# Rescheduling of the GpSimd slot scatters and paired accumulations, and of the TensorE edge sums, within the node step

A Trainium2 kernel in raw Bass, reviewed for correctness before it was run.

## The reference

~~~python
import numpy as np
import jax
import jax.numpy as jnp
def _softmax(x, axis=-1):
    return jax.nn.softmax(x, axis=axis)
def _gelu(x):
    return jax.nn.gelu(x, approximate=True)
def _silu(x):
    return jax.nn.silu(x)
def _sigmoid(x):
    return jax.nn.sigmoid(x)
def _layernorm(x, axis=-1, eps=1e-05):
    m = jnp.mean(x, axis=axis, keepdims=True)
    v = jnp.var(x, axis=axis, keepdims=True)
    return (x - m) / jnp.sqrt(v + eps)
def _scatter_add(tgt, idx, src, axis=0):
    return tgt.at[idx].add(src)
def _segment_sum(src, seg, n):
    return jax.ops.segment_sum(src, seg, n)
kernel_name = 'mk_gps_d1_gnn_r8_6ba634'
def setup_inputs(seed: int=0):
    np.random.seed(seed)
    _w = jnp.asarray
    def _rec_inputs():
        import jax
        import jax.numpy as jnp
        _gk = jax.random.key(seed)
        x = -0.0003713 + 1 * jax.random.normal(jax.random.fold_in(_gk, 1), (6250, 256), jnp.float32)
        src = jax.random.randint(jax.random.fold_in(_gk, 2), (200000,), 0, 6250, jnp.int32)
        dst = jnp.minimum((6250 * jax.random.uniform(jax.random.fold_in(_gk, 3), (200000,)) ** 2.0).astype(jnp.int32), 49999)
        _o = jnp.argsort(dst, stable=True)
        src = src[_o]
        dst = dst[_o]
        return (x, src, dst)
    x, src, dst = _rec_inputs()
    def _L0_gnn_setup():
        import jax, jax.numpy as jnp
        import numpy as np
        N_NODES = 6250
        D = 256
        N_EDGES = 37500
        key = jax.random.key(seed)
        ks = jax.random.split(key, 6)
        s = 1.0 / np.sqrt(D)
        x = jax.random.normal(ks[0], (N_NODES, D), dtype=jnp.float32)
        edge_index = jax.random.randint(ks[1], (2, N_EDGES), 0, N_NODES, dtype=jnp.int64)
        W_l = jax.random.normal(ks[2], (D, D), dtype=jnp.float32) * s
        b_l = jnp.zeros((D,), dtype=jnp.float32)
        W_r = jax.random.normal(ks[3], (D, D), dtype=jnp.float32) * s
        W_ln = jax.random.normal(ks[4], (D, D), dtype=jnp.float32) * s
        return {'x': x, 'edge_index': edge_index, 'W_l': W_l, 'b_l': b_l, 'W_r': W_r, 'W_ln': W_ln}
    _L0_gnn_all = _L0_gnn_setup()
    _L0_gnn_in = {k: v for k, v in _L0_gnn_all.items() if k in ('W_l', 'b_l', 'W_r', 'W_ln')}
    del _L0_gnn_all
    def _L0_mix_setup():
        import jax, jax.numpy as jnp
        import numpy as np
        MIDC = 256
        HEADS = 8
        HEADC = MIDC // HEADS
        EPS = 1e-05
        def _ln(x, gamma, beta):
            mu = jnp.mean(x, axis=-1, keepdims=True)
            var = jnp.var(x, axis=-1, keepdims=True)
            return (x - mu) * jax.lax.rsqrt(var + EPS) * gamma + beta
        key = jax.random.key(seed)
        ks = jax.random.split(key, 8)
        B, HW, C = (8, 512, MIDC)
        s = 1.0 / np.sqrt(C)
        return {'x': jax.random.normal(ks[0], (B, HW, C), jnp.float32), 'w_qkv': jax.random.normal(ks[1], (C, 3 * C), jnp.float32) * s, 'b_qkv': jnp.zeros((3 * C,), jnp.float32), 'kln_g': jnp.ones((HEADC,), jnp.float32), 'kln_b': jnp.zeros((HEADC,), jnp.float32), 'vln_g': jnp.ones((HEADC,), jnp.float32), 'vln_b': jnp.zeros((HEADC,), jnp.float32), 'w1': jax.random.normal(ks[2], (C, C), jnp.float32) * s, 'b1': jnp.zeros((C,), jnp.float32), 'w2': jax.random.normal(ks[3], (C, C), jnp.float32) * s, 'b2': jnp.zeros((C,), jnp.float32)}
    _L0_mix_all = _L0_mix_setup()
    _L0_mix_in = {k: v for k, v in _L0_mix_all.items() if k in ('w_qkv', 'b_qkv', 'kln_g', 'kln_b', 'vln_g', 'vln_b', 'w1', 'b1', 'w2', 'b2')}
    del _L0_mix_all
    def _L0_ffn_setup():
        import jax, jax.numpy as jnp
        import numpy as np
        B, S, D, F, E, K = (8, 256, 256, 1024, 8, 2)
        key = jax.random.key(seed)
        ks = jax.random.split(key, 10)
        s = 0.02
        return {'x': jax.random.normal(ks[0], (B, S, D), dtype=jnp.float32), 'Wr': jax.random.normal(ks[1], (D, E), dtype=jnp.float32) * s, 'W1s': jax.random.normal(ks[2], (D, F), dtype=jnp.float32) * s, 'b1s': jnp.zeros((F,), dtype=jnp.float32), 'W2s': jax.random.normal(ks[3], (F, D), dtype=jnp.float32) * s, 'b2s': jnp.zeros((D,), dtype=jnp.float32), 'W1p': jax.random.normal(ks[4], (E, D, F), dtype=jnp.float32) * s, 'b1p': jnp.zeros((E, F), dtype=jnp.float32), 'W2p': jax.random.normal(ks[5], (E, F, D), dtype=jnp.float32) * s, 'b2p': jnp.zeros((E, D), dtype=jnp.float32)}
    _L0_ffn_all = _L0_ffn_setup()
    _L0_ffn_in = {k: v for k, v in _L0_ffn_all.items() if k in ('Wr', 'W1s', 'b1s', 'W2s', 'b2s', 'W1p', 'b1p', 'W2p', 'b2p')}
    del _L0_ffn_all
    return {'x': x, 'src': src, 'dst': dst, 'L0_gnn_W_l': _L0_gnn_in['W_l'], 'L0_gnn_b_l': _L0_gnn_in['b_l'], 'L0_gnn_W_r': _L0_gnn_in['W_r'], 'L0_gnn_W_ln': _L0_gnn_in['W_ln'], 'L0_mix_w_qkv': _L0_mix_in['w_qkv'], 'L0_mix_b_qkv': _L0_mix_in['b_qkv'], 'L0_mix_kln_g': _L0_mix_in['kln_g'], 'L0_mix_kln_b': _L0_mix_in['kln_b'], 'L0_mix_vln_g': _L0_mix_in['vln_g'], 'L0_mix_vln_b': _L0_mix_in['vln_b'], 'L0_mix_w1': _L0_mix_in['w1'], 'L0_mix_b1': _L0_mix_in['b1'], 'L0_mix_w2': _L0_mix_in['w2'], 'L0_mix_b2': _L0_mix_in['b2'], 'L0_ffn_Wr': _L0_ffn_in['Wr'], 'L0_ffn_W1s': _L0_ffn_in['W1s'], 'L0_ffn_b1s': _L0_ffn_in['b1s'], 'L0_ffn_W2s': _L0_ffn_in['W2s'], 'L0_ffn_b2s': _L0_ffn_in['b2s'], 'L0_ffn_W1p': _L0_ffn_in['W1p'], 'L0_ffn_b1p': _L0_ffn_in['b1p'], 'L0_ffn_W2p': _L0_ffn_in['W2p'], 'L0_ffn_b2p': _L0_ffn_in['b2p']}
def reference(x, src, dst, L0_gnn_W_l, L0_gnn_b_l, L0_gnn_W_r, L0_gnn_W_ln, L0_mix_w_qkv, L0_mix_b_qkv, L0_mix_kln_g, L0_mix_kln_b, L0_mix_vln_g, L0_mix_vln_b, L0_mix_w1, L0_mix_b1, L0_mix_w2, L0_mix_b2, L0_ffn_Wr, L0_ffn_W1s, L0_ffn_b1s, L0_ffn_W2s, L0_ffn_b2s, L0_ffn_W1p, L0_ffn_b1p, L0_ffn_W2p, L0_ffn_b2p):
    import jax
    import jax.numpy as jnp
    def _L0_gnn_ref(x, edge_index, W_l, b_l, W_r, W_ln):
        import jax, jax.numpy as jnp
        import numpy as np
        N_NODES = 6250
        D = 256
        N_EDGES = 37500
        n = x.shape[0]
        src = edge_index[0]
        dst = edge_index[1]
        msg_sum = jax.ops.segment_sum(x[src], dst, num_segments=n)
        cnt = jax.ops.segment_sum(jnp.ones_like(dst, dtype=x.dtype), dst, num_segments=n)
        mean = msg_sum / jnp.maximum(cnt, 1.0)[:, None]
        sage = mean @ W_l.T + b_l + x @ W_r.T
        out = jax.nn.relu(sage)
        out = out @ W_ln.T
        out = out + x
        return jax.nn.relu(out)
    def _L0_mix_ref(x, w_qkv, b_qkv, kln_g, kln_b, vln_g, vln_b, w1, b1, w2, b2):
        import jax, jax.numpy as jnp
        import numpy as np
        MIDC = 256
        HEADS = 8
        HEADC = MIDC // HEADS
        EPS = 1e-05
        def _ln(x, gamma, beta):
            mu = jnp.mean(x, axis=-1, keepdims=True)
            var = jnp.var(x, axis=-1, keepdims=True)
            return (x - mu) * jax.lax.rsqrt(var + EPS) * gamma + beta
        B, HW, C = x.shape
        bias = x
        qkv = (x @ w_qkv + b_qkv).reshape(B, HW, HEADS, 3 * HEADC)
        qkv = qkv.transpose(0, 2, 1, 3)
        q, k, v = jnp.split(qkv, 3, axis=-1)
        k = _ln(k, kln_g, kln_b)
        v = _ln(v, vln_g, vln_b)
        kv = jnp.einsum('bhnd,bhne->bhde', k, v) / HW
        out = jnp.einsum('bhnd,bhde->bhne', q, kv)
        out = out.transpose(0, 2, 1, 3).reshape(B, HW, C)
        ret = out + bias
        h = jax.nn.gelu(ret @ w1 + b1, approximate=False)
        return h @ w2 + b2 + bias
    def _L0_ffn_ref(x, Wr, W1s, b1s, W2s, b2s, W1p, b1p, W2p, b2p):
        import jax, jax.numpy as jnp
        import numpy as np
        B, S, D, F, E, K = (8, 256, 256, 1024, 8, 2)
        gelu = lambda t: jax.nn.gelu(t, approximate=False)
        shared = gelu(x @ W1s + b1s) @ W2s + b2s
        rw = jax.nn.softmax(x @ Wr, axis=-1)
        topw, topi = jax.lax.top_k(rw, K)
        topw = topw / jnp.sum(topw, axis=-1, keepdims=True)
        mask = jnp.sum(jax.nn.one_hot(topi, E, dtype=topw.dtype) * topw[..., None], axis=-2)
        h = gelu(jnp.einsum('bsd,edf->bsef', x, W1p) + b1p)
        priv = jnp.einsum('bsef,efd->bsed', h, W2p) + b2p
        routed = jnp.einsum('bsed,bse->bsd', priv, mask)
        return shared + routed
    edge_index = jnp.stack([src, dst])
    xn = _layernorm(x, axis=-1)
    x = x + _L0_gnn_ref(xn, edge_index, L0_gnn_W_l, L0_gnn_b_l, L0_gnn_W_r, L0_gnn_W_ln) + _L0_mix_ref(xn[None], L0_mix_w_qkv, L0_mix_b_qkv, L0_mix_kln_g, L0_mix_kln_b, L0_mix_vln_g, L0_mix_vln_b, L0_mix_w1, L0_mix_b1, L0_mix_w2, L0_mix_b2)[0]
    x = x + _L0_ffn_ref(_layernorm(x, axis=-1)[None], L0_ffn_Wr, L0_ffn_W1s, L0_ffn_b1s, L0_ffn_W2s, L0_ffn_b2s, L0_ffn_W1p, L0_ffn_b1p, L0_ffn_W2p, L0_ffn_b2p)[0]
    return x
_drawn_inputs = setup_inputs
def setup_inputs(seed=0):
    import zlib
    import numpy as np
    out = dict(_drawn_inputs(seed))
    spreads = {'L0_gnn_b_l': (0.0, 0.393),
     'L0_mix_b_qkv': (0.0, 0.322),
     'L0_mix_kln_g': (1.0, 0.6),
     'L0_mix_kln_b': (0.0, 0.534),
     'L0_mix_vln_g': (1.0, 0.6),
     'L0_mix_vln_b': (0.0, 0.479),
     'L0_mix_b1': (0.0, 0.318),
     'L0_mix_b2': (0.0, 0.1),
     'L0_ffn_b1s': (0.0, 0.665),
     'L0_ffn_b2s': (0.0, 0.1),
     'L0_ffn_b1p': (0.0, 0.8),
     'L0_ffn_b2p': (0.0, 0.299)}
    factors = {}
    for name, (base, spread) in spreads.items():
        noise = np.random.default_rng([zlib.crc32(name.encode()), seed]).standard_normal(out[name].shape)
        drawn = base * np.exp(spread * noise) if base else spread * noise
        out[name] = jnp.asarray(drawn.astype(out[name].dtype))
    for name, factor in factors.items():
        out[name] = (out[name] * factor).astype(out[name].dtype)
    return out
~~~

## The kernel before

This version passed the check below.

Parts that the change does not touch are left out, as marked.

~~~python
import concourse.bass as bass
from concourse import mybir
from contextlib import ExitStack
F32 = mybir.dt.float32
I16 = mybir.dt.int16
I32 = mybir.dt.int32
U32 = mybir.dt.uint32
ALU = mybir.AluOpType
ACT = mybir.ActivationFunctionType
AX = mybir.AxisListType.X
RMAX = bass.bass_isa.ReduceOp.max
IND = bass.IndirectOffsetOnAxis
ds = bass.ds
P = 128
NODES, D = 6250, 256
EDGES = 200000
NT = -(-NODES // P)
NP = NT * P
KD = D // P
U = 7
RING = 4
KT = 7
KI = -(-NT // KT)
NKV = NT
SLOT = ((0, 1), (2, 3), (4, 5), (6,))
assert KI * KT == NT
NI = -(-EDGES // (P * U * RING))
NG = NI * RING
HEADS, HC = 8, 32
NH2 = 2 * HEADS
F = 1024
KF = F // P
E, TOPK = 8, 2
AHEAD = 2
PADROWS = NP + P
AREA = NP + P
SLOTS = E * AREA + P
BOTH = 2 * P
LAG = -(-(E * (BOTH - 1) + 1) // (TOPK * P))
PICK = LAG + 2
FIRST = PICK + 1
PAIRS = NT + 1 - FIRST
REST = NT * TOPK - 2 * PAIRS
STEPS = (REST * P + E * (P - 1)) // P
STEPS += STEPS % 2
EPS = 1e-5
XCH = 7
RW = D + 2
def node_steps(eng, p_r, begin, step, plain):
    touched = eng.alloc_register("touched")
    eng.reg_mov(p_r, 0)
    def both(edges):
        with eng.If_lt(p_r, 1):
            step(0, edges, second=False)
        with eng.Else():
            step(eng.snap(p_r, min_val=1, max_val=NT - 1), edges)
        eng.reg_add(p_r, p_r, 1)
    with eng.Fori(KI, NI) as it:
        edges = begin(it)
        eng.reg_mov(touched, edges[1])
        with eng.If_lt(p_r, touched):
            both(edges)
        with eng.Else():
            plain(edges)
    p = eng.snap(p_r, min_val=0, max_val=NT - 1)
    with eng.Fori(p, NT):
        both(None)
    step(NT, None, first=False)
class Word:
    def __init__(self, eng, row, most, name="word"):
        self.eng, self.row, self.most = eng, row, most
        self.word = eng.alloc_register(name)
    def look_up(self, it):
        self.eng.reg_mov(self.word, self.eng.value_load(self.row[:, ds(NI - it, 1)], min_val=0, max_val=self.most))
    def now(self):
        return self.eng.snap(self.word, min_val=0, max_val=self.most)
class Own:
    def __init__(self, eng, sem, ready):
        self.eng, self.sem, self.ready = eng, sem, ready
        self.done = eng.alloc_register("own_done")
        eng.reg_mov(self.done, 0)
    def step(self, ins, constant_wait=False):
        ins.then_inc(self.sem, 1)
        self.eng.reg_add(self.done, self.done, 1)
        if constant_wait:
            self.eng.wait_ge(*self.ready)
        self.eng.wait_ge(self.sem, self.done)
def gps_layer(nc, x, idx, dst, wl, bl, wr, wln, wkv, bkv, wq, bq, kvg, kvb, w1, b1, w2, b2, wrt,
# ... lines 89 to 91 left out
    with ctx:
        def sb(name, shape, dt=F32):
            return ctx.enter_context(nc.sbuf_tensor(name, shape, dt))
        def pb(name, shape):
            return ctx.enter_context(nc.psum_tensor(name, shape, F32))
        def sem(name):
            return ctx.enter_context(nc.semaphore(name))
        xn_d = nc.dram_tensor("xn_d", [NKV * P, D], F32, kind="Internal").ap()
        slot_d = nc.dram_tensor("slot_d", [SLOTS, RW], F32, kind="Internal").ap()
# ... lines 101 to 152 left out
        NS = NG + 2
# ... lines 154 to 225 left out
        WIDE, SEVERAL = 2 ** RING, 4 ** RING
        names = """wts const dstin xin xn xnst aggz ext extr span own_dve
            idx0 idx1 idx2 idx3 oneh pass_ added xoneh xpass
            wk wkc kvt kvtc proj kvn sq ssq ve sd kvp kvs kvc kvcs kvm at atc bqk bqc m1 c1
            xr xnr mean tm tc sage mix1 relu g1 mix2 x2 ve2 sd2 xf xfp txf xfc lg h gl y o ost
            mx ex sel cnt pos pay sc tab
            pick taken rows rin rb dt dtc dh dgl dy dyg dw1 dw2
            bp w1p0 w1p1 w2p0 w2p1 pads tok0 tok1 bias0 bias1 xg0 xg1 yt ytc yh ygl yy yg0 yg1 scat""".split()
        S = {n: sem(f"s_{n}") for n in names}
# ... lines 235 to 252 left out
        WTS = 16 * len(loads)
        @block.sync
        def _(sp):
# ... lines 256 to 281 left out
            sp.dma_start(b2p_s, b2p.unsqueeze(0).to_broadcast([P, E, D])).then_inc(S["bp"], 16)
            e_r, o_r, picks = (sp.alloc_register(n) for n in ("expert", "first_row", "picks"))
            for r in (e_r, o_r, picks):
                sp.reg_mov(r, 0)
            unpicked, unpaired = sp.alloc_register("unpicked"), sp.alloc_register("unpaired")
            sp.reg_mov(unpicked, PICK - 1)
            sp.reg_mov(unpaired, FIRST - 1)
            def look_up_pick():
                sp.reg_add(picks, picks, 1)
                sp.wait_ge(S["const"], 3)
                sp.wait_ge(S["pick"], picks)
# ... lines 293 to 295 left out
            def load_pair(p):
# ... lines 297 to 309 left out
                sp.dma_start(w2p_s[0], w2p[ds(e, 1), :, :].squeeze(0).rearrange("(j p) d -> p j d", p=P)
                             ).then_inc(S["dw2"], 16)
            def step(p, edges, first=True, second=True):
                t, done = at_tile(p), p * -1 + NT
                if first:
# ... lines 315 to 317 left out
                if edges is not None:
                    plain(edges)
                if second and first:
                    if not isinstance(p, int):
                        with sp.If_lt(unpicked, p_r):
                            look_up_pick()
                            load_pair(p)
                if second:
                    sp.wait_ge(S["o"], p + 1)
                    sp.dma_start(rows(out, done), o_s[:, :]).then_inc(S["ost"], 16)
            rev_r = sp.alloc_register("next_rows")
            def plain(edges):
                rev = edges[0] * -1 + (NI - 1)
                sp.reg_mov(rev_r, sp.snap(rev - ((rev + 63) >> 6)))
# ... lines 332 to 337 left out
            word.look_up(KI)
            p_r = sp.alloc_register("tile")
            node_steps(sp, p_r, lambda it: (it, word.now() >> RING), step, plain)
            sp.wait_ge(S["tab"], 1)
            flag, turned = sp.alloc_register("flag"), sp.alloc_register("turned")
            def load_weights(h, s):
                e = sp.value_load(tabi_s[0:1, 0, ds(s, 1)], min_val=0, max_val=E - 1)
# ... lines 345 to 358 left out
            sp.wait_ge(S["pads"], 16 * (E + 1))
            for h in range(2):
                load_rows(h, h)
            sp.wait_ge(S["dh"], KF * (PAIRS + 1))
            sp.wait_ge(S["dy"], PAIRS + 1)
            for load in load_weights(1, 1):
                load()
            with sp.Fori(0, STEPS // 2) as it:
                for h in range(2):
                    s = 2 * it + h
                    o = sp.value_load(tabi_s[0:1, 1, ds(s + AHEAD, 1)], min_val=0, max_val=SLOTS - P)
                    same = sp.value_load(tabi_s[0:1, 2, ds(s + AHEAD, 1)], min_val=0, max_val=1)
                    sp.reg_mov(turned, sp.snap(s + 1))
                    sp.wait_ge(S[f"tok{h}"], it + 1)
                    sp.wait_ge(S["yt"], turned)
                    sp.dma_start(xg_s[h], slot_d[ds(o, P), :]).then_inc(S[f"xg{h}"], 16)
                    sp.reg_mov(flag, same)
                    with sp.If_lt(flag, 1):
                        first, second = load_weights(h, s + AHEAD)
                        sp.wait_ge(S["yh"], s * KF + KF)
                        first()
                        sp.wait_ge(S["yy"], s + 1)
                        second()
                    with sp.Else():
                        sp.wait_ge(S["yh"], s * KF + KF)
                        sp.dma_start(tick_s[h], w1p[0, 0:1, 0:KF]).then_inc(S[f"w1p{h}"], 16)
                        sp.dma_start(tick_s[2 + h], w1p[0, 0:1, 0:KF]).then_inc(S[f"w2p{h}"], 16)
            for h in range(2):
                sp.wait_ge(S[f"w1p{h}"], 16 * (STEPS // 2 + 1))
                sp.wait_ge(S[f"w2p{h}"], 16 * (STEPS // 2 + 1))
                sp.wait_ge(S[f"xg{h}"], 16 * (STEPS // 2 + 1))
        @block.gpsimd
        def _(pool):
            nc.gpsimd.memset(ones_s[:, :], 1.0).then_inc(S["const"], 1)
            nc.gpsimd.memset(eps_s[:, :], EPS)
            nc.gpsimd.memset(zero_s[:, :], 0.0).then_inc(S["const"], 1)
            for b in range(RING):
                last = nc.gpsimd.memset(ring[b][:, :, D:RW], 1.0)
            last.then_inc(S["const"], 1)
            pool.wait_ge(S["const"], 3)
            for i in (2, 3):
                pool.dma_start(out[NP + i * P // 4:NP + (i + 1) * P // 4, :], zero_s[0:P // 4, :]
                               ).then_inc(S["scat"], 16)
                pool.dma_start(slot_d[SLOTS - P + i:SLOTS - P + i + 1, 0:D], zero_s[0:1, :]).then_inc(S["sc"], 16)
            nc.gpsimd.memset(agg_s[:, :, :], 0.0).then_inc(S["aggz"], 1)
            pool.wait_ge(S["ext"], 1)
            nc.gpsimd.partition_all_reduce(extr_s[:, :], ext_s[:, :], P, RMAX).then_inc(S["extr"], 1)
            pool.wait_ge(S["xnst"], 16 * (NT // XCH))
            turn = pool.alloc_register("turn")
            turn16 = pool.alloc_register("turn16")
            group = pool.alloc_register("group")
            pool.reg_mov(group, 1)
            pool.reg_mov(turn16, 16)
            def gather_edges(b):
                pool.wait_ge(S["const"], 3)
                pool.wait_ge(S[f"idx{b}"], turn16)
                pool.wait_ge(S["pass_"], group)
                for u in range(U):
                    pool.indirect_dma_start(
                        out=ring[b][:, u, 0:D], out_offset=None, in_=xn_d,
                        in_offset=IND(ap=idx_s[b][:, u:u + 1], axis=0)).then_inc(s_row[b], 16)
                pool.reg_add(group, group, 1)
            def plain(edges):
                for b in range(RING):
                    gather_edges(b)
                pool.reg_add(turn16, turn16, 16)
            with pool.Fori(0, KI) as it:
                plain((it,))
            def next_edges(edges):
                word.look_up(edges[0] + 1)
                plain(edges)
            def scatter_slots():
                pool.wait_ge(S["const"], 3)
                pool.wait_ge(S["pay"], turn)
                for k in range(TOPK):
                    pool.indirect_dma_start(out=slot_d, out_offset=IND(ap=posi_s[:, k:k + 1], axis=0),
                                            in_=xfp_s[:, k, :], in_offset=None).then_inc(S["sc"], 16)
            def add_pair(h):
                pool.wait_ge(S["const"], 3)
                pool.wait_ge(S["dyg"], pairs)
                pool.wait_ge(S["scat"], pairs32)
                pool.wait_ge(S["ost"], stored)
                pool.indirect_dma_start(out=out, out_offset=IND(ap=stok2_s[:, h:h + 1], axis=0),
                                        in_=yg2_s[:, h, :], in_offset=None, compute_op=ALU.add).then_inc(S["scat"], 16)
            def step(p, edges, first=True, second=True):
                if edges is not None:
                    word.look_up(edges[0] + 1)
                for b in range(RING):
                    if edges is not None:
                        gather_edges(b)
                    if b == 1 and second:
                        with pool.If_lt(unpaired, turn):
                            pool.reg_add(pairs, pairs, 1)
                            pool.reg_add(stored, stored, 16)
                            add_pair(0)
                    if b == 2 and second:
                        with pool.If_lt(one, turn):
                            scatter_slots()
                        with pool.If_lt(unpaired, turn):
                            add_pair(1)
                            pool.reg_add(pairs32, pairs32, 32)
                if edges is not None:
                    pool.reg_add(turn16, turn16, 16)
                pool.reg_add(turn, turn, 1)
            pool.wait_ge(S["sc"], 32)
            pool.reg_mov(turn, 0)
            one = pool.alloc_register("one")
            pool.reg_mov(one, 1)
            pool.wait_ge(S["span"], 2)
            word = Word(pool, word_s[0:1, 0, :], WIDE * NT - 1)
            word.look_up(KI)
            unpaired, pairs, pairs32, stored = (pool.alloc_register(n) for n in ("unpaired", "pairs", "pairs32", "stored"))
            pool.reg_mov(unpaired, FIRST)
            pool.reg_mov(pairs, 1)
            pool.reg_mov(pairs32, 32)
            pool.reg_mov(stored, 16 * (FIRST - 2))
            p_r = pool.alloc_register("tile")
            node_steps(pool, p_r, lambda it: (it, word.now() >> RING), step, next_edges)
            scatter_slots()
            pool.wait_ge(S["ost"], 16 * NT + 16)
            pool.reg_add(pairs, pairs, 1)
            add_pair(0)
            pool.wait_ge(S["scat"], 32 * PAIRS + 16)
            add_pair(1)
            turn2 = pool.alloc_register("turn2")
            pool.reg_mov(turn2, 2)
            done16 = pool.alloc_register("done16")
            pool.reg_mov(done16, 32 * (PAIRS + 1))
            with pool.Fori(0, STEPS // 2) as it:
                for h in range(2):
                    pool.wait_ge(S["const"], 3)
                    pool.wait_ge(S[f"yg{h}"], turn2)
                    pool.wait_ge(S["scat"], done16)
                    pool.indirect_dma_start(out=out, out_offset=IND(ap=stok_s[h][:, 0:1], axis=0),
                                            in_=yg_s[h][:, :], in_offset=None, compute_op=ALU.add
                                            ).then_inc(S["scat"], 16)
                    pool.reg_add(done16, done16, 16)
                pool.reg_add(turn2, turn2, 1)
            pool.wait_ge(S["scat"], 32 * (PAIRS + 1) + 16 * STEPS)
        @block.scalar
        def _(act):
            with act.Fori(0, NT // XCH) as c:
                act.wait_ge(S["ve"], c + 1)
                nc.scalar.activation(sd_s[:, 0:XCH], ve_s[:, 0:XCH], ACT.Sqrt).then_inc(S["sd"], 1)
                act.wait_ge(S["xn"], c + 1)
                act.dma_start(xn_d[ds(c * (XCH * P), XCH * P), :].rearrange("(t p) d -> p t d", p=P),
                              x_s[:, ds(c * XCH, XCH), :]).then_inc(S["xnst"], 16)
            act.wait_ge(S["const"], 3)
            act.wait_ge(S["wts"], WTS)
            def copy_xt_kv(m):
                act.wait_ge(S["kvt"], m + 1)
                if m >= 2:
                    act.wait_ge(S["proj"], m - 1)
                nc.scalar.activation(xt_s[:, m % 2 * 2:m % 2 * 2 + 2, :], p_t[:, 0:2, :], ACT.Identity,
                                     bias=ones_s[:, 0:1]).then_inc(S["kvtc"], 1)
            def plus_one(m):
                act.wait_ge(S["kvn"], m + 1)
                if m >= 2:
                    act.wait_ge(S["kvs"], m - 1)
                nc.scalar.activation(kvp_s[m % 2].rearrange("p c s e -> p (c s e)"), kvn_s, ACT.Identity,
                                     scale=valid_s[:, m:m + 1], bias=valid_s[:, m:m + 1]).then_inc(S["kvp"], 1)
            copy_xt_kv(0)
            for m in range(NT):
                if m + 1 < NT:
                    copy_xt_kv(m + 1)
                if m:
                    plus_one(m - 1)
                act.wait_ge(S["proj"], m + 1)
                if m:
                    act.wait_ge(S["ssq"], m)
                nc.scalar.activation(sq_s, p_kv[m], ACT.Square).then_inc(S["sq"], 1)
                act.wait_ge(S["ssq"], m + 1)
                nc.scalar.activation(sd_s[:, :], ve_s[:, :], ACT.Sqrt, bias=eps_s[:, 0:1], scale=1.0 / HC
                                     ).then_inc(S["sd"], 1)
            plus_one(NT - 1)
            act.wait_ge(S["bqk"], 1)
            nc.scalar.activation(c_s[:, 0:2], p_h[1][:, 0, 0:2], ACT.Copy).then_inc(S["bqc"], 1)
            for n in ("tc", "relu", "g1"):
                act.sem_inc(S[n], 1)
            act.sem_inc(S["gl"], KF + 1)
            act.sem_inc(S["xfp"], 1)
            pairs, unpaired = act.alloc_register("pairs"), act.alloc_register("unpaired")
            act.reg_mov(pairs, 0)
            act.reg_mov(unpaired, FIRST - 1)
            def pair(between=None):
                act.reg_add(pairs, pairs, 1)
                k = act.snap(pairs, min_val=1, max_val=PAIRS)
                act.wait_ge(S["dt"], k + 1)
                nc.scalar.activation(xgt_s[:, :, :].rearrange("p k t -> p (k t)"), p_a[:, :, :].rearrange("p a b -> p (a b)"),
                                     ACT.Copy).then_inc(S["dtc"], 1)
                act.wait_ge(S["rb"], k)
                for j in range(KF):
                    if between is not None and j == KF // 2:
                        between()
                    act.wait_ge(S["dh"], k * KF + j + 1)
                    nc.scalar.activation(hid2_s[:, j, :], p_h[j % 2][:, 0:2, :].rearrange("p a b -> p (a b)"), ACT.Gelu,
                                         bias=b1_h[0][:, j:j + 1]).then_inc(S["dgl"], 1)
            def step(p, edges, first=True, second=True):
                def gelus(*js):
                    for j in js if second else ():
                        act.wait_ge(S["h"], p * KF + j + 1)
                        nc.scalar.activation(hid_s[:, j, :], p_h[(j + 1) % 2][:, 0, :], ACT.Gelu,
# ... lines 561 to 570 left out
                nc.scalar.activation(warm_s[:, :], zero_s[:, 0:1], ACT.Gelu)
                if second:
                    act.wait_ge(S["txf"], p)
                    act.wait_ge(S["y"], p)
# ... lines 575 to 577 left out
                    if not isinstance(p, int):
                        with act.If_lt(unpaired, p_r):
                            pair()
                    elif p >= FIRST:
# ... lines 582 to 600 left out
                gelus(5)
                if second and first:
                    keep_xf()
                gelus(6)
                if edges is not None:
                    word.look_up(edges[0] + 1)
                gelus(7)
                if second and first:
                    exps()
                if first:
# ... lines 611 to 614 left out
            word.look_up(KI)
            p_r = act.alloc_register("tile")
            node_steps(act, p_r, lambda it: (it, word.now() >> RING), step, lambda edges: word.look_up(edges[0] + 1))
            act.sem_inc(S["ygl"], 2)
# ... lines 619 to 633 left out
        def _(dve):
            V = nc.vector
            own = Own(dve, S["own_dve"], (S["const"], 3))
            for n in ("x2", "o", "pos", "pay", "yg0", "yg1", "rin", "taken", "dyg"):
                dve.sem_inc(S[n], 1)
            dve.wait_ge(S["dstin"], 16)
# ... lines 640 to 701 left out
            V.memset(word_s[:, :, 0:1], 0.0).then_inc(S["span"], 1)
            xq = dve.alloc_register("extra_dve")
            dve.reg_mov(xq, 1)
            dve.wait_ge(S["span"], 2)
# ... lines 706 to 713 left out
            def add(b, t):
                a = agg_s[:, ds(t, 1), :]
                return V.tensor_tensor(a, a, p_agg[b % 2].unsqueeze(1), ALU.add)
            wide = dve.alloc_register("wide_dve")
            several = [dve.alloc_register(f"several{i}") for i in range(2)]
            last_r = dve.alloc_register("last_tile")
            word = Word(dve, word_s[0:1, 1, :], SEVERAL * NT - 1)
            tiles = Word(dve, word_s[0:1, 2, :], 64 ** RING - 1, "last_tiles")
# ... lines 722 to 727 left out
            def extra(g, b, hi):
                lo = dve.value_load(span_s[0:1, ds(g + NS, 1)], min_val=0, max_val=NT - 1)
                with dve.Fori(lo, hi) as t:
# ... lines 731 to 734 left out
                    own.step(add(b, t))
                    dve.reg_add(xq, xq, 1)
            def prepare(edges, b, later=False):
                state(edges, b)
# ... lines 739 to 813 left out
            dve.reg_mov(several[0], lo)
            with dve.If_lt(several[0], last_r):
                extra(start, 0, hi)
            dve.reg_mov(several[0], 0)
# ... lines 818 to 844 left out
            own.step(V.tensor_copy(cur, base_s[0:1, :]), True)
            pairs, picks, e_next, e_now = (dve.alloc_register(n) for n in ("pairs", "picks", "expert_next", "expert_now"))
            unpicked, unpaired = dve.alloc_register("unpicked"), dve.alloc_register("unpaired")
            for r, v in ((pairs, 0), (picks, 0), (e_next, 0), (e_now, 0), (unpicked, PICK - 1), (unpaired, FIRST - 1)):
                dve.reg_mov(r, v)
            def pair_in():
                dve.reg_add(pairs, pairs, 1)
                dve.reg_mov(e_now, e_next)
                k = dve.snap(pairs, min_val=1, max_val=PAIRS)
# ... lines 854 to 864 left out
            def pick(p):
                dve.reg_add(picks, picks, 1)
                k = dve.snap(picks, min_val=1, max_val=PAIRS)
                dve.wait_ge(S["const"], 3)
# ... lines 869 to 961 left out
            def payload(p):
# ... lines 963 to 970 left out
                V.tensor_tensor(xfp_s[:, 1, D + 1:RW], rv_s[:, 5:6], rv_s[:, 1:2], ALU.mult
                                ).then_inc(S["pay"], 1)
            def gnn_mix(p):
                dve.wait_ge(S["xr"], 16 * p + 16)
# ... lines 975 to 998 left out
            def tables():
# ... lines 1000 to 1031 left out
                V.tensor_scalar(tabi_s[:, 1, :], tabf_s[:, 4, :], float(SLOTS - P), None, ALU.add).then_inc(S["tab"], 1)
            def step(p, edges, first=True, second=True):
                summing = edges is not None
                def paired(part, least, after):
                    if not isinstance(p, int):
                        with dve.If_lt(least, p_r):
                            part()
                    elif p >= after:
# ... lines 1040 to 1045 left out
                if first:
                    mean(p, edges)
                if second:
                    paired(pair_in, unpaired, FIRST)
                if second and not first:
                    choose(p)
                    position(p)
# ... lines 1053 to 1057 left out
                if summing:
                    prepare_rest(edges, 1)
                if second:
                    choose(p)
                    if first:
                        paired(lambda: pick(p), unpicked, PICK)
                if summing:
                    finish(edges, 1)
                    state(edges, 3)
                    narrow(edges, 3)
                if second:
                    paired(pair_out, unpaired, FIRST)
                    position(p)
                if summing:
# ... lines 1072 to 1076 left out
                if first:
                    gnn_mix(p)
                if second:
                    shared_out(p)
                if first:
                    normalise(p)
                if summing:
                    prepare_rest(edges, 4)
                    finish(edges, 3)
                    prepare_next(at_group(edges[0], RING + 1))
                if second and first:
                    paired(next_bias, unpicked, PICK)
                if second:
                    payload(p)
            def plain(edges):
                prepare(edges, 1)
                for b in range(RING):
# ... lines 1094 to 1099 left out
            dve.sem_inc(S["ex"], 1)
            p_r = dve.alloc_register("tile")
            node_steps(dve, p_r, begin, step, plain)
            def rows_in(h, s, n):
                dve.wait_ge(S["const"], 3)
# ... lines 1105 to 1126 left out
        def _(pe):
# ... lines 1128 to 1131 left out
            pe.sem_inc(S["pass_"], RING)
            xq = pe.alloc_register("extra_pe")
            pe.reg_mov(xq, 1)
            wide = pe.alloc_register("wide_pe")
            def sums(b):
                for u in range(U):
# ... lines 1138 to 1143 left out
            def aggregate(edges, b):
# ... lines 1145 to 1148 left out
                with pe.If_eq(wide, 1):
                    hi = pe.value_load(span_s[0:1, ds(at_group(it, b), 1)], min_val=0, max_val=NT - 1)
                    lo = pe.value_load(span_s[0:1, ds(at_group(it, b) + NS, 1)], min_val=0, max_val=NT - 1)
                    with pe.Fori(lo, hi):
                        pe.wait_ge(S["const"], 3)
                        pe.wait_ge(S["xoneh"], xq)
                        sums(b).then_inc(S["xpass"], 1)
                        pe.reg_add(xq, xq, 1)
                pe.wait_ge(S["oneh"], g + 1)
                sums(b).then_inc(S["pass_"], 1)
# ... lines 1159 to 1236 left out
            pe.sem_inc(S["dh"], KF)
            pairs, unpaired = pe.alloc_register("pairs"), pe.alloc_register("unpaired")
            pe.reg_mov(pairs, 0)
            pe.reg_mov(unpaired, FIRST - 1)
            pe.wait_ge(S["c1"], 1)
            def transpose_xf(p):
# ... lines 1243 to 1262 left out
            def sage(p):
# ... lines 1264 to 1270 left out
                m.then_inc(S["sage"], 1)
            def mix_hidden(p, second):
                if second:
                    pe.wait_ge(S["pos"], p + 1)
                for j in range(KD):
# ... lines 1276 to 1287 left out
                m.then_inc(S["mix2"], 1)
            def shared_up(p, j):
                if j >= 2:
                    pe.wait_ge(S["gl"], p * KF + j)
                for k in range(KD):
                    m = mm(p_h[(j + 1) % 2][:, 0, :], w1s_s[:, k, j * P:(j + 1) * P], xft_s[:, k, :],
                           start=k == 0, stop=k == KD - 1)
                m.then_inc(S["h"], 1)
            def shared_down(p, j):
                pe.wait_ge(S["gl"], p * KF + j + 2)
                m = mm(p_y[:, 0, :], hid_s[:, j, :], w2s_s[:, j, :], start=j == 0, stop=j == KF - 1)
                if j == KF - 1:
                    m.then_inc(S["y"], 1)
            def pair_no():
                return pe.snap(pairs, min_val=0, max_val=PAIRS - 1)
            def pair_rows(p):
                pe.wait_ge(S["rows"], 16 * pair_no() + 16)
                pe.wait_ge(S["x2"], p + 1)
                for h in range(2):
                    for k in range(KD):
                        m = transpose(p_a[:, 2 * k + h, :], rows2_s[:, h, k * P:(k + 1) * P])
                m.then_inc(S["dt"], 1)
            def pair_up(j):
                d = pair_no()
                if j == 0:
                    pe.wait_ge(S["dtc"], d + 1)
                    pe.wait_ge(S["dw1"], 16 * d + 16)
                if j >= 2:
                    pe.wait_ge(S["dgl"], d * KF + (j - 1))
                for c in range(KD):
                    m = mm(p_h[j % 2][:, 0:2, :].rearrange("p a b -> p (a b)"), w1p_s[0][:, c, j * P:(j + 1) * P], xgt_s[:, c, :],
                           start=c == 0, stop=c == KD - 1)
                m.then_inc(S["dh"], 1)
            def pair_down(p, j):
                d = pair_no()
                if j == 0:
                    pe.wait_ge(S["dw2"], 16 * d + 16)
                    pe.wait_ge(S["o"], p)
                pe.wait_ge(S["dgl"], d * KF + (j + 1))
                for h in range(2):
                    m = mm(p_y[:, h, :], hid2_s[:, j, h * P:(h + 1) * P], w2p_s[0][:, j, :],
                           start=j == 0 and h == 0, stop=j == KF - 1, skip_group_check=True)
                if j == KF - 1:
                    m.then_inc(S["dy"], 1)
            def step(p, edges, first=True, second=True):
                def sum_group(b):
                    if edges is not None:
                        aggregate(edges, b)
                def count():
                    pe.wait_ge(S["sel"], p)
                    mm(p_c[:, 0, E:2 * E], triu_s[:, :], sel_s[:, :], start=True, stop=True)
                    mm(p_c[:, 0, 2 * E:3 * E], ones_s[:, :], sel_s[:, :], start=True, stop=True
                       ).then_inc(S["cnt"], 1)
                def first_half():
                    pair_rows(p)
                    logits(p)
                    pair_up(0)
                    pair_up(1)
                    if not first:
                        count()
                    for j in range(KF // 2):
                        pair_down(p, j)
                        pair_up(j + 2)
                def second_half():
                    for j in range(KF // 2, KF):
                        pair_down(p, j)
                        if j + 2 < KF:
                            pair_up(j + 2)
                    pe.reg_add(pairs, pairs, 1)
                sum_group(0)
                sum_group(1)
                if second:
                    transpose_xf(p)
                    if not isinstance(p, int):
                        with pe.If_lt(unpaired, p_r):
                            first_half()
                        with pe.Else():
                            logits(p)
                    elif p >= FIRST:
                        first_half()
                    else:
                        logits(p)
                if second:
                    if not isinstance(p, int):
                        with pe.If_lt(unpaired, p_r):
                            second_half()
                    elif p >= FIRST:
                        second_half()
                    if first:
                        count()
                    shared_up(p, 0)
                    shared_up(p, 1)
                sum_group(2)
                if first:
                    transpose_xn_mean(p)
                if second:
                    pe.wait_ge(S["o"], p)
                    pe.wait_ge(S["dyg"], pe.snap(pairs, min_val=0, max_val=PAIRS) + 1)
                for j in range(KF):
                    if second:
                        shared_down(p, j)
                        if j + 2 < KF:
                            shared_up(p, j + 2)
                    if j == 1 and first:
                        sage(p)
                    if j == 2 and first:
                        mix_hidden(p, second)
                    if j == 3 and first:
                        gnn(p)
                    if j == 4 and first:
                        mix(p)
                sum_group(3)
            def plain(edges):
                for b in range(RING):
                    aggregate(edges, b)
            p_r = pe.alloc_register("tile")
            node_steps(pe, p_r, begin, step, plain)
            pe.wait_ge(S["o"], NT + 1)
            pe.wait_ge(S["added"], NG + 1)
            def transposes(s, h, n):
                pe.wait_ge(S[f"xg{h}"], 16 * n)
                for k in range(KD):
                    m = transpose(p_t[:, k, :], xg_s[h][:, k * P:(k + 1) * P])
                m.then_inc(S["yt"], 1)
            def up(s, h, j):
                pe.wait_ge(S["ygl"], s * KF + j + 1)
                for k in range(KD):
                    m = mm(p_h[j % 2][:, 0, :], w1p_s[1 - h][:, k, j * P:(j + 1) * P], yxt_s[h][:, k, :],
                           start=k == 0, stop=k == KD - 1)
                m.then_inc(S["yh"], 1)
            def ready(s, h, n):
                pe.wait_ge(S["ytc"], s + 1)
                pe.wait_ge(S[f"w1p{h}"], 16 * n)
            transposes(0, 0, 1)
            ready(0, 0, 1)
            up(0, 0, 0)
            up(0, 0, 1)
            with pe.Fori(0, STEPS // 2) as it:
                for h in range(2):
                    s = 2 * it + h
                    pe.wait_ge(S[f"yg{h}"], it + 1)
                    pe.wait_ge(S[f"w2p{h}"], 16 * it + 16)
                    for j in range(KF):
                        pe.wait_ge(S["ygl"], s * KF + j + 3)
                        m = mm(y_bank[h], hid_s[:, j, :], w2p_s[1 - h][:, j, :],
                               start=j == 0, stop=j == KF - 1)
                        if j == KF - 1:
                            m.then_inc(S["yy"], 1)
                        if j + 2 == KF:
                            ready(s + 1, 1 - h, it + 1 + h)
                        if j + 2 < KF:
                            up(s, h, j + 2)
                        else:
# ... lines 1441 to 1443 left out
_WEIGHTS = ["wl", "bl", "wr", "wln", "wkv", "bkv", "wq", "bq", "kvg", "kvb", "w1", "b1", "w2", "b2", "wrt",
            "w1s", "b1s", "w2s", "b2s", "w1p", "b1p", "w2p", "b2p"]
_CONSTS = ["ident", "triu", "valid", "iota", "tcol", "eoff", "hmask", "slot0"]
def kernel(**inputs):
# ... lines 1448 to 1497 left out
    for name in ["x", "idx", "dst"] + _WEIGHTS + _CONSTS:
        arr = np.ascontiguousarray(a[name])
        arrays[f"in_{name}"] = arr
        args[name] = nc.dram_tensor(f"in_{name}", arr.shape, mybir.dt.from_np(arr.dtype), kind="ExternalInput").ap()
    out = nc.dram_tensor("out_rows", (PADROWS, D), F32, kind="ExternalOutput").ap()
# ... lines 1503 to 1506 left out
~~~

## The change

GpSimd should stop stalling edge gathers on the current tile's routing payload. A `paid` counter lets each slot scatter run one step later, after the first gather of a step or of a plain edge group, and two scatters drain after the loop. Both halves of a paired expert result are now added to `out` together after the second gather. On TensorE the second edge sum moves behind the transposes, the logits and the first half of the paired expert work, so that work starts sooner.

~~~diff
--- before.py
+++ after.py
@@ -425,15 +425,21 @@
             with pool.Fori(0, KI) as it:
                 plain((it,))
             def next_edges(edges):
                 word.look_up(edges[0] + 1)
-                plain(edges)
+                for b in range(RING):
+                    gather_edges(b)
+                    if b == 0:
+                        with pool.If_lt(paid, turn):
+                            scatter_slots()
+                pool.reg_add(turn16, turn16, 16)
             def scatter_slots():
                 pool.wait_ge(S["const"], 3)
-                pool.wait_ge(S["pay"], turn)
+                pool.wait_ge(S["pay"], paid)
                 for k in range(TOPK):
                     pool.indirect_dma_start(out=slot_d, out_offset=IND(ap=posi_s[:, k:k + 1], axis=0),
                                             in_=xfp_s[:, k, :], in_offset=None).then_inc(S["sc"], 16)
+                pool.reg_add(paid, paid, 1)
             def add_pair(h):
                 pool.wait_ge(S["const"], 3)
                 pool.wait_ge(S["dyg"], pairs)
                 pool.wait_ge(S["scat"], pairs32)
@@ -445,26 +451,25 @@
                     word.look_up(edges[0] + 1)
                 for b in range(RING):
                     if edges is not None:
                         gather_edges(b)
+                    if b == 0 and second:
+                        with pool.If_lt(paid, turn):
+                            scatter_slots()
                     if b == 1 and second:
                         with pool.If_lt(unpaired, turn):
                             pool.reg_add(pairs, pairs, 1)
                             pool.reg_add(stored, stored, 16)
-                            add_pair(0)
-                    if b == 2 and second:
-                        with pool.If_lt(one, turn):
-                            scatter_slots()
-                        with pool.If_lt(unpaired, turn):
-                            add_pair(1)
+                            for h in range(2):
+                                add_pair(h)
                             pool.reg_add(pairs32, pairs32, 32)
                 if edges is not None:
                     pool.reg_add(turn16, turn16, 16)
                 pool.reg_add(turn, turn, 1)
             pool.wait_ge(S["sc"], 32)
             pool.reg_mov(turn, 0)
-            one = pool.alloc_register("one")
-            pool.reg_mov(one, 1)
+            paid = pool.alloc_register("paid")
+            pool.reg_mov(paid, 2)
             pool.wait_ge(S["span"], 2)
             word = Word(pool, word_s[0:1, 0, :], WIDE * NT - 1)
             word.look_up(KI)
             unpaired, pairs, pairs32, stored = (pool.alloc_register(n) for n in ("unpaired", "pairs", "pairs32", "stored"))
@@ -473,9 +478,10 @@
             pool.reg_mov(pairs32, 32)
             pool.reg_mov(stored, 16 * (FIRST - 2))
             p_r = pool.alloc_register("tile")
             node_steps(pool, p_r, lambda it: (it, word.now() >> RING), step, next_edges)
-            scatter_slots()
+            for _ in range(2):
+                scatter_slots()
             pool.wait_ge(S["ost"], 16 * NT + 16)
             pool.reg_add(pairs, pairs, 1)
             add_pair(0)
             pool.wait_ge(S["scat"], 32 * PAIRS + 16)
@@ -1354,9 +1360,8 @@
                         if j + 2 < KF:
                             pair_up(j + 2)
                     pe.reg_add(pairs, pairs, 1)
                 sum_group(0)
-                sum_group(1)
                 if second:
                     transpose_xf(p)
                     if not isinstance(p, int):
                         with pe.If_lt(unpaired, p_r):
@@ -1366,8 +1371,9 @@
                     elif p >= FIRST:
                         first_half()
                     else:
                         logits(p)
+                sum_group(1)
                 if second:
                     if not isinstance(p, int):
                         with pe.If_lt(unpaired, p_r):
                             second_half()
~~~

## The check

The check is the build for the chip, then a run in the instruction-level simulator with its race detector on. The run must end, and the outputs must be finite and agree with the reference within bounds. The ways it can end:

A. it passes
B. a data race: two accesses to the same memory (SBUF, PSUM or DRAM) that nothing orders, a PSUM bank conflict among them
C. a semaphore race: a wait that different increments can meet, or an increment or clear that is not ordered with a wait and can change what the wait sees
D. deadlock or hang: instructions wait on each other for ever, whether the build finds the cycle, the simulator stops, or the run times out
E. NaN or inf turns up in an output or on the way
F. wrong values: finite, but they differ from the reference by more than the check allows
G. a read of memory that was never written or still holds another tile's data, or an access out of bounds
H. the build refuses the kernel: no space, an operand or instruction that the hardware rules do not allow, or a check of the builder such as low-precision accumulation
I. the chip stops the program with an error

## The review, before the run

Sizes: NT = 49, KI = 7, NI = 56, LAG = 8, PICK = 10, FIRST = 11, PAIRS = 39.

**Scatter counts.** VectorE seeds `pay` with 1 and `payload(p)` adds one, so payload k is ready at k+1. `paid` starts at 2 and grows with each scatter, so scatter k waits for exactly payload k. At step p, `turn` is p and `paid` is p-1 or p. `If_lt(paid, turn)` brings it to p, whether or not a plain group already took that scatter. After step 49, 47 scatters are done and the tail issues 48 and 49. `sc` ends at 32 + 49·32 = 1600, as before. Extra plain groups cannot scatter twice, because `paid` then equals `turn`.

**Deadlock through the later scatter (least trusted).** Scatter p-1 used to run in Pool step p. It now runs after gather 0 of the next edge iteration, or in step p+1 once edges are gone. Whoever refills `xfp_s` and `posi_s` in step p must wait for it.
- That gather needs `pass_` from `sum_group(0)` of step p. This comes first in the TensorE step, and its one-hot comes from `prepare_rest(edges, 4)` if the group is wide and from an earlier call otherwise, and both precede `payload`.
- It also needs the index load. SP issues that in `plain(edges)`, before `load_pair(p)`, so a `load_pair(p)` that waits for scatter p-1 does not block it.
- Pool step p must finish. Its adds need `pair_out(p-1)`, which precedes `position(p-1)` and `payload(p-1)`. Scatter p-2 is issued at b = 0, before those adds.
- A wait for scatter p itself in `load_pair(p)` would close a cycle while edges remain. Its wait is not shown, but `pick(p)` runs before `position(p)` and has no use for that payload.
- Without edges, step p+1 follows step p directly. Step 49's own refill is released by the first tail scatter.

**Scatter buffers and overlap.** Payload k overwrites the single `xfp_s`, so it must follow scatter k-1's completion. Scatter k waits for payload k, so scatters of different tiles still do not overlap. Waits on `sc` count completions, so issuing later does not weaken them.

**Paired adds.** In steps 12 to 49, `pairs` runs 2 to 39 and the tail uses 40; `dyg` ends at 1 + 39 = 40. `pairs32` reaches 32 + 38·32 = 1248 at the tail, and the tail's half wait is 1264. Neither half waited for the other in the loop before, so issuing them together removes no ordering. Each half takes different rows of one expert's list, and a token picks an expert at most once, so destinations are distinct. `ost` is still checked against `stored`, 16(p-2).

The Trainium skill's DMA page warns that two transfers sharing a semaphore can satisfy an intermediate count together. Pool's loop waits use whole pairs, and the tail's half count remains serialised. A half-count wait in the omitted `pair_out` would be the exposure.

**TensorE order.** `finish(edges, 1)` comes after `choose` and `pick`, so VectorE can supply the next logits reader before it needs the moved sum. In a step with edges, `first_half` needs `rows`, `dw1`, `dw2`, `x2 >= p+1`, `o >= p`, ScalarE's `dtc` and `dgl`, and what `logits` waits for. None needs VectorE to pass its group 1 finish. `second_half` and `dy` follow `sum_group(1)`, whose rows were gathered at b = 1 before Pool's add waits.

The early `oneh` wait also gave incidental ordering. The visible replacements are explicit: `x2` for `p_a`, `o` for `p_y`, and in-order ScalarE plus `dtc` for `p_h`. The omitted waits in `transpose_xf` and `logits` are a small race risk.

**PSUM accumulation.** `sum_group(1)` now runs while `p_y` holds a partial `pair_down` sum. Per the Trainium skill's PSUM page, a starting matmul clears written bits across its 2 KiB bank. An aggregate of at least 257 fp32 columns cannot share a bank with `p_y`, whose two 256-column halves fill one.

**Safe.** `one` has no remaining use. `paid` is set before its first execution. Nested conditionals follow existing forms. Shapes, dtypes, indices and arithmetic are unchanged, and no new memory is read.

A 77%, B 6%, C 4%, D 8%, E 0.5%, F 2.5%, G 1%, H 0.5%, I 0.5%.
Forecast: A.

## The result

The version passed the check. It also gave the right result on a Trainium2 chip.

## An earlier try

An earlier version of this change deadlocked:

~~~text
DeadlockException: Deadlock detected!
simulate(): machine quiescent with 11 timeline(s) still parked — deadlock:
  core 0 I-12729: parked on DeviceAcquire { device: Engine { engine: PE, component: WAIT_STAGE }, role: OTHER, parts: DeviceParts { mask: 65535, mode: 0 } }
  core 0 I-12729: parked on SemWait { wait: SyncWait { sync_type: semaphore, id: 160, ant_name: Some("s_gl"), wait_mode: sem_ge_reg, wait_value: None, wait_reg: Some("PE_tmp_12726") }, receive_overhead_ns: 29 }
  core 0 I-12731: parked on DeviceAcquire { device: Engine { engine: PE, component: WAIT_STAGE }, role: OTHER, parts: DeviceParts { mask: 65535, mode: 0 } }
  core 0 I-13877: parked on SemWait { wait: SyncWait { sync_type: semaphore, id: 162, ant_name: Some("s_o"), wait_mode: sem_ge_reg, wait_value: None, wait_reg: Some("SP_tmp_274") }, receive_overhead_ns: 0 }
  core 0 I-1519: parked on SemWait { wait: SyncWait { sync_type: semaphore, id: 116, ant_name: Some("s_pass_"), wait_mode: sem_ge_reg, wait_value: None, wait_reg: Some("Pool_group") }, receive_overhead_ns: 8 }
[cut]
~~~

From that version to this one:

~~~diff
--- before.py
+++ after.py
@@ -420,19 +420,24 @@
                 pool.reg_add(group, group, 1)
             def plain(edges):
                 for b in range(RING):
                     gather_edges(b)
                 pool.reg_add(turn16, turn16, 16)
             with pool.Fori(0, KI) as it:
                 plain((it,))
             def next_edges(edges):
                 word.look_up(edges[0] + 1)
-                plain(edges)
+                for b in range(RING):
+                    gather_edges(b)
+                    if b == 0:
+                        with pool.If_lt(paid, turn):
+                            scatter_slots()
+                pool.reg_add(turn16, turn16, 16)
             def scatter_slots():
                 pool.wait_ge(S["const"], 3)
                 pool.wait_ge(S["pay"], paid)
                 for k in range(TOPK):
                     pool.indirect_dma_start(out=slot_d, out_offset=IND(ap=posi_s[:, k:k + 1], axis=0),
                                             in_=xfp_s[:, k, :], in_offset=None).then_inc(S["sc"], 16)
                 pool.reg_add(paid, paid, 1)
             def add_pair(h):
                 pool.wait_ge(S["const"], 3)
@@ -442,34 +447,33 @@
                 pool.indirect_dma_start(out=out, out_offset=IND(ap=stok2_s[:, h:h + 1], axis=0),
                                         in_=yg2_s[:, h, :], in_offset=None, compute_op=ALU.add).then_inc(S["scat"], 16)
             def step(p, edges, first=True, second=True):
                 if edges is not None:
                     word.look_up(edges[0] + 1)
                 for b in range(RING):
                     if edges is not None:
                         gather_edges(b)
                     if b == 0 and second:
-                        with pool.If_lt(two, turn):
+                        with pool.If_lt(paid, turn):
                             scatter_slots()
                     if b == 1 and second:
                         with pool.If_lt(unpaired, turn):
                             pool.reg_add(pairs, pairs, 1)
                             pool.reg_add(stored, stored, 16)
                             for h in range(2):
                                 add_pair(h)
                             pool.reg_add(pairs32, pairs32, 32)
                 if edges is not None:
                     pool.reg_add(turn16, turn16, 16)
                 pool.reg_add(turn, turn, 1)
             pool.wait_ge(S["sc"], 32)
             pool.reg_mov(turn, 0)
-            two, paid = pool.alloc_register("two"), pool.alloc_register("paid")
-            pool.reg_mov(two, 2)
+            paid = pool.alloc_register("paid")
             pool.reg_mov(paid, 2)
             pool.wait_ge(S["span"], 2)
             word = Word(pool, word_s[0:1, 0, :], WIDE * NT - 1)
             word.look_up(KI)
             unpaired, pairs, pairs32, stored = (pool.alloc_register(n) for n in ("unpaired", "pairs", "pairs32", "stored"))
             pool.reg_mov(unpaired, FIRST)
             pool.reg_mov(pairs, 1)
             pool.reg_mov(pairs32, 32)
             pool.reg_mov(stored, 16 * (FIRST - 2))
~~~

## Which parts matter

Each of these was run through the same check:

- the change without its part at lines 429 to 432 (from `plain(edges)`) of the kernel before: deadlocked ("DeadlockException: Deadlock detected! / simulate(): machine quiescent with 11 timeline(s) still parked — deadlock: /   core 0 I-12728: parked on DeviceAcquire { device: Engine { engine: PE, component: WAIT_STAGE }, role: OTHER, parts: DeviceParts { mask: 65535, mode: 0 } }")
- the change without its part at lines 436 to 436 (from `def add_pair(h):`) of the kernel before: failed with a data race ("RaceCondition: Single-core race (core 0) / READ(posi_s) without proper synchronization with prior op WRITE(posi_s) which is DVE instruction #585, but this READ is only synchronized with DVE instructions through #575. / Prior Instruction I-8376 : DVE TensorCopy wait:S[s_sc]>=R[DVE_tmp_8373] out=[dt.int32@posi_s_set:[[2, 128], [1, 2]]] in=[dt.float32@rv_s_set+8:[[16, 128], [1, 2]]] ")

## Why

The riskiest place is the delayed slot scatter. `xfp_s` and `posi_s` have one set each, so tile p's payload may be written only after scatter p-1 has read the old one. The race report of the run without `reg_add` shows a wait of this kind, its threshold held in a register: the VectorE write of `posi_s` carries `wait:S[s_sc]>=R[DVE_tmp_8373]`.

**Where scatter p-1 stands.** After step p, from p = 2 on, `turn` is p+1 and `paid` is p. The next Pool iteration, plain or step, therefore takes scatter p-1 under `with pool.If_lt(paid, turn):`, right after its gather 0 where it has one. Without the scatter in `next_edges`, scatter p-1 would come only in Pool step p+1, after all four gathers of every plain iteration in between.

**What the gathers need.** `pass_` is seeded with `RING` = 4 and `group` starts at 1, so gather b of iteration i waits for the sum of slot b of iteration i-1. In the TensorE step, `sum_group(0)` stands first and `sum_group(3)` last, after the `shared_up` and `shared_down` loop with its `gl` waits.

**The earlier try.** It had no scatter in the plain iteration. In Pool order, gathers 1 to 3 of a plain iteration stood before scatter p-1. Gather 3 waits for `sum_group(3)` of step p. That stands behind the `gl` waits on TensorE. The step-p work that reuses `xfp_s` and `posi_s` waits for scatter p-1. The report fits: Pool is parked on `s_pass_` with `Pool_group`, TensorE on `s_gl`, SP on `s_o`. The link from `gl` through ScalarE or VectorE back to `s_sc` lies in omitted code and the cut part of the report, so it is inferred.

That try already had `pool.wait_ge(S["pay"], paid)`. The other difference, the guard `two` against `paid`, is neutral while plain iterations never scatter. So the scatter in `next_edges` is what the fix consists of. It also follows that the test data has at least one plain iteration where this matters. Now gather 0 is the one gather of that iteration before the scatter, and its `pass_` wait needs no sum later than `sum_group(0)`.

The run without lines 429 to 432 also deadlocked, but it separates less. It removes the plain scatter and also puts back `wait_ge(S["pay"], turn)`. With that wait, Pool step 3 asks for payload 2 before issuing scatter 1, and the refill waits for scatter 1. That alone could stop the machine.

**What orders `posi_s` reads.** `pay` is seeded with 1, so payload k brings it to k+1. `paid` starts at 2 and `pool.reg_add(paid, paid, 1)` follows each scatter, so scatter k waits for payload k. Without that line the wait stays at 2, every later scatter passes at once, and the simulator reported `READ(posi_s) without proper synchronization`.

**Totals.** After Pool step 49, `paid` is 49 and 47 scatters are done. The tail's two make 49. One tail scatter would leave the last payload out of `slot_d` (not run). Keeping the guard `two` beside the plain scatter would let `paid` run a step ahead after a plain scatter; by the count, 48 scatters would then precede the tail, and its second scatter would wait for a 50th payload that never comes (not run).

**Paired adds.** The loop waits on `scat` in whole pairs: 32 at step 12, then 32 more each step, 1248 for the tail's first half. The tail's second half still waits for 1264. Issuing both halves together removes no wait, since both used the same `pairs32` before.

**TensorE order.** Moving `sum_group(1)` behind `first_half` keeps the group order 0 to 3, so the `pass_` arithmetic stands. Neither this move nor the paired adds was run alone. The pass shows only that they hold together with the rest on this data. The waits in `position`, `payload`, `load_pair` and the ScalarE step are omitted, so their exact counts are not settled here.

## On a chip

The version also gave the right result on a Trainium2 chip, so the open matter is timing and data not seen in these runs: which iterations are plain depends on `dst`. The Trainium skill's DMA page warns that concurrent accumulating DMAs into the same bytes lose additions, and that transfers sharing a semaphore can fill an intermediate count. The code answers between pairs with whole-pair waits on `scat`, and in the tail with a serialised half wait. Inside a loop pair no wait on `scat` separates the two halves, so their destination rows must differ. The waits in `pair_out` are omitted.

## The review in hindsight

The forecast was right, and the decisive step was placing the scatter: "It now runs after gather 0 of the next edge iteration", joined with "That gather needs `pass_` from `sum_group(0)` of step p. This comes first in the TensorE step". The earlier try shows that the scatter in plain iterations separates a pass from a deadlock; other places inside such an iteration were not run. The review also named that place as the one deserving the least trust.

The scatter count, with `paid` against `turn` and two scatters in the tail, was worked out with numbers and agrees with the code from step 2 on; in steps 0 and 1 `paid` is still 2. The review derived the wait on `sc` before the refill from buffer reuse. The race report later showed such a wait on the `posi_s` write.

There are two small gaps. "its one-hot comes from `prepare_rest(edges, 4)`" covers only a wide group; for any other group the one-hot comes from elsewhere in omitted code, which the review did not name. The review also did not say that the scatter in the plain iteration is indispensable, although its own chain points to it: gathers 1 to 3 of that iteration need sums that come later in the TensorE step.

## What to carry to other kernels

When a consumer is moved one step later in a loop with several kinds of iteration, check in every kind whether it still runs before the first wait that depends on work the consumer itself releases. Count how far ahead the issuing engine may run, here one iteration per ring slot, and check what stands before the consumer on the shortest and on the longest path. When a consumer is no longer tied to the step number, give it its own counter for both guard and wait, advance it after every use, and check the count left for the drain after the loop; here, without the advance, the wait passed on a stale count and the read raced.
